# A change to a kernel

A Trainium2 kernel in raw Bass. Each change is traced through the code before it is run; then its result is given, and at the end why.

## The inputs

The reference program's inputs, by name, type and shape:

~~~text
L0_attn_x: float32 [4, 1024, 128]
L0_attn_Wqkv_w: float32 [384, 128]
L0_attn_Wqkv_b: float32 [384]
L0_attn_gn_w: float32 [128]
L0_attn_gn_b: float32 [128]
L0_attn_out_w: float32 [128, 128]
L0_attn_out_b: float32 [128]
L0_ffn_router_w: float32 [16, 128]
L0_ffn_bias: float32 [16]
L0_ffn_gate_w: float32 [16, 128, 128]
L0_ffn_up_w: float32 [16, 128, 128]
L0_ffn_down_w: float32 [16, 128, 128]
L0_ffn_sh_gate_w: float32 [128, 256]
L0_ffn_sh_up_w: float32 [128, 256]
L0_ffn_sh_down_w: float32 [256, 128]
~~~

## The kernel

This version passes the check below. Parts that the changes do not touch are left out, as marked.

~~~python
from contextlib import ExitStack
import concourse.bass as bass
from concourse import mybir
F32 = mybir.dt.float32
F32R = mybir.dt.float32r
ALU = mybir.AluOpType
ACT = mybir.ActivationFunctionType
AX = mybir.AxisListType
P = 128
HEAD = 4
EPS = 1e-5
GROUPS, PER_GROUP = 4, 4
TOP_GROUPS, TOP_K = 2, 4
ROUTED_SCALE = 2.5
SHARED = 2
BLOCK = 512
TILES = BLOCK // P
NEAR_ZERO = 2.0 ** -24
TAKEN = -2.0 ** 126
FIRSTS = (3.0e38, 2.5e38, 2.0e38, 1.5e38)
def macaron_kernel(nc, x, Wqkv_w, Wqkv_b, gn_w, gn_b, out_w, out_b, router_w, bias,
                   gate_w, up_w, down_w, sh_gate_w, sh_up_w, sh_down_w, out):
    BATCH, SEQ, D = x.shape
    E = router_w.shape[0]
    UNITS = SHARED + E
    PAIR = 2 * UNITS
    BT = SEQ // P
    NBLK = BATCH * SEQ // BLOCK
    STEPS = 2 * NBLK
    PAIRS = STEPS // 2
    LAST = PAIRS - 1
    ATT0, ATT1 = 2, BATCH + 2
    LAG = 4
    TS = 2
    SLOTS = 4
    ESEM = 4
    CSEM = 2
    AHEAD = 10
    ROUTE_OPS = 20
    CONSTS = 11
    IDENT_AT = 4
    ATT_OPS = 20
    assert D == P and BT * P == SEQ and NBLK == 2 * BATCH and E == GROUPS * PER_GROUP
    x_v = x.rearrange("b (p j) d -> b p j d", j=BT)
    out_v = out.rearrange("b (p h j) d -> b h p j d", h=2, j=TILES)
    ctx = ExitStack()
    with ctx:
        def sb(name, shape, dt=F32):
            return ctx.enter_context(nc.sbuf_tensor(name, shape, dt))
        def pb(name):
            return ctx.enter_context(nc.psum_tensor(name, [P, 512], F32))
        def sem(name):
            return ctx.enter_context(nc.semaphore(name))
        X = sb("X", [P, BATCH * BT, P])
        W_in = sb("W_in", [P, UNITS, 3, P])
        W_hi = sb("W_hi", [P, UNITS, 3, P], F32R)
        W_lo = sb("W_lo", [P, UNITS, 3, P], F32R)
        XT = sb("XT", [P, BLOCK])
        XT_hi = sb("XT_hi", [P, 2, BLOCK], F32R)
        XT_lo = sb("XT_lo", [P, 2, BLOCK], F32R)
        S = sb("S", [P, 2, BLOCK])
        T = sb("T", [P, TS, BLOCK])
        A = sb("A", [P, SLOTS, BLOCK])
        A_hi = sb("A_hi", [P, SLOTS, BLOCK], F32R)
        A_lo = sb("A_lo", [P, SLOTS, BLOCK], F32R)
        CB = sb("CB", [P, E, BLOCK])
        YT = sb("YT", [P, BLOCK])
        bst = sb("bst", [P, TILES, 6])
        parts = sb("parts", [P, 5, TILES])
        nmean = sb("nmean", [P, TILES])
        vareps = sb("vareps", [P, TILES])
        rstd = sb("rstd", [P, TILES])
        shift = sb("shift", [P, TILES])
        XN = sb("XN", [P, TILES, P])
        lg = sb("lg", [P, TILES, E])
        near = sb("near", [P, TILES, E])
        sil = sb("sil", [P, TILES, E])
        rcl = sb("rcl", [P, TILES, E])
        score = sb("score", [P, TILES, E])
        sel = sb("sel", [P, TILES, E])
        hi2 = sb("hi2", [P, TILES * GROUPS, 2])
        pairs3 = sb("pairs3", [P, TILES * GROUPS, 3])
        gsc = sb("gsc", [P, TILES, GROUPS])
# ... lines 84 to 95 left out
        CT = sb("CT", [E * TILES, P])
# ... lines 97 to 100 left out
        before = sb("before", [P, TILES, GROUPS, GROUPS])
# ... lines 102 to 104 left out
        RT = sb("RT", [P, E])
# ... lines 106 to 124 left out
        XA = sb("XA", [P, BT, P + 1])
        XAT = sb("XAT", [P, BT, P])
        GS = sb("GS", [P, P + 1])
# ... lines 128 to 135 left out
        AT = sb("AT", [P, P + 1])
# ... lines 137 to 159 left out
        combT = nc.dram_tensor("combT", [STEPS, E, BLOCK], F32, kind="Internal").ap()
# ... lines 161 to 175 left out
        logits_done, silu_route, route_seq = sem("logits_done"), sem("silu_route"), sem("route_seq")
# ... lines 177 to 188 left out
        def gate_left(step, w):
            if w < SHARED:
                return silu_done, UNITS * step + w + 1
            return gate_weighted, E * step + w - SHARED + 1
        @block.sync
        def _(sp):
# ... lines 195 to 211 left out
            for dst, src in ((Wq[:, 0:P], Wqkv_w[0:P]),
# ... lines 213 to 221 left out
                sp.dma_start(dst, src).then_inc(small_in, 16)
            def spread_weights(t, first):
                sp.wait_ge(ct_ready, t + 1)
                sp.dma_start(combT[bass.ds(t, 1)].rearrange("o e (j p) -> (o e j) p", p=P),
                             CT[:, :]).then_inc(ct_stored, 16)
                sp.wait_ge(ct_stored, 16 * (t + 1))
                for g in range(E // CSEM):
                    if not first:
                        sp.wait_ge(gate_weighted, E * (t - 1) + (g + 1) * CSEM)
                    src = combT[bass.ds(t, 1), g * CSEM:(g + 1) * CSEM, :]
                    sp.dma_start(CB[:, g * CSEM:(g + 1) * CSEM, :],
                                 src.broadcast_to([P, CSEM, BLOCK])).then_inc(cb_in[g], 16)
            def store(t):
                sp.wait_ge(x_updated, t + 1)
                blk = t - NBLK
                dst = out_v[bass.ds(blk // 2, 1), bass.ds(blk % 2, 1)]
                sp.dma_start(dst.rearrange("b h p j d -> (b h p) j d"),
                             X[:, bass.ds(blk * TILES, TILES), :]).then_inc(stored, 16)
# ... lines 240 to 248 left out
        def _(pool):
            def split_low(unit):
                pool.wait_ge(w_hi_done, unit + 1)
                pool.tensor_tensor(W_lo[:, unit, :, :], W_in[:, unit, :, :],
                                   W_hi[:, unit, :, :].bitcast(F32),
                                   ALU.subtract).then_inc(w_lo_done, 1)
            def split_activations(n, slot):
                pool.wait_ge(high_done, n + 1)
                pool.tensor_tensor(A_lo[:, slot, :], A[:, slot, :], A_hi[:, slot, :].bitcast(F32),
                                   ALU.subtract).then_inc(low_done, 1)
            def step_rstd(t):
                pool.wait_ge(stats_seq, 4 * (t + 1))
                pool.tensor_tensor(rstd[:, :], vareps[:, :], half[:, 0:TILES],
                                   ALU.pow).then_inc(rstd_ready, 1)
                pool.wait_ge(rstd_ready, 2 * t + 1)
                pool.tensor_tensor(shift[:, :], nmean[:, :], rstd[:, :], ALU.mult).then_inc(rstd_ready, 1)
            def next_low(t, q):
                pool.wait_ge(xt_hi_ready, t + 1)
                pool.tensor_tensor(XT_lo[:, q, :], XT[:, :], XT_hi[:, q, :].bitcast(F32),
                                   ALU.subtract).then_inc(xt_lo_ready, 1)
# ... lines 269 to 272 left out
            pool.affine_select(out=ident[:, :], in_=ident[:, :], compare_op=ALU.not_equal, fill=1.0,
                               base=0, pattern=[[-1, P]], channel_multiplier=1).then_inc(const_seq, 1)
            step_rstd(0)
            pool.memset(before[:, :, :, :], 1.0).then_inc(const_seq, 1)
# ... lines 277 to 280 left out
            pool.affine_select(out=before[:, :, :, :], in_=before[:, :, :, :], compare_op=ALU.is_ge,
                               fill=0.0, base=-1, pattern=[[0, TILES], [1, GROUPS], [-1, GROUPS]],
                               channel_multiplier=0).then_inc(const_seq, 1)
            heads = blk1[:, :].rearrange("p (h c) -> p h c", c=HEAD)
            pool.affine_select(out=heads, in_=heads, compare_op=ALU.is_ge, fill=0.0, base=0,
                               pattern=[[-HEAD, P // HEAD], [0, HEAD]],
                               channel_multiplier=1).then_inc(const_seq, 1)
            pool.wait_ge(const_seq, 10)
            pool.affine_select(out=heads, in_=heads, compare_op=ALU.is_ge, fill=0.0, base=HEAD - 1,
                               pattern=[[HEAD, P // HEAD], [0, HEAD]],
                               channel_multiplier=-1).then_inc(const_seq, 1)
            def pair(p, first, attention, last):
                n = PAIR * p
                for u in range(PAIR):
                    w, s = u % UNITS, u // UNITS
                    early = first and s == 0
                    if early and u < 3:
                        split_low(2 * SHARED + 2 * u)
                        split_low(2 * SHARED + 2 * u + 1)
                    if early and w == 1:
                        step_rstd(1)
                    if w == 13 and not last:
                        step_rstd(2 * p + s + 2)
                    if w == (7 if early else 1) and not (last and s == 1):
                        next_low(2 * p + s + 1, (s + 1) % 2)
                    if attention and u == 3:
                        pool.wait_ge(att_seq, ATT_OPS * (p - ATT0) + 4)
                        pool.tensor_tensor(arstd[:, :], avar[:, :], half[:, :],
                                           ALU.pow).then_inc(att_pow, 1)
                        pool.wait_ge(att_pow, 3 * (p - ATT0) + 1)
                        pool.tensor_tensor(ashift[:, :], anmean[:, :], arstd[:, :],
                                           ALU.mult).then_inc(att_pow, 1)
                    if attention and u == 27:
                        pool.wait_ge(att_seq, ATT_OPS * (p - ATT0) + 15)
                        pool.tensor_tensor(grstd[:, :], gvar[:, :], half[:, 0:1],
                                           ALU.pow).then_inc(att_pow, 1)
                    if not (first and u == 0):
                        split_activations(n + u - 1, (u - 1) % SLOTS)
            for unit in range(2 * SHARED):
                split_low(unit)
            pool.wait_ge(route_seq, ROUTE_OPS)
            pair(0, True, False, False)
            for p in range(1, ATT0):
# ... lines 324 to 331 left out
        def _(pe):
            def product(dst, hi_w, lo_w, hi_x, lo_x, start, stop):
                pe.matmul(dst, hi_w, hi_x, start=start, stop=False)
                pe.matmul(dst, lo_w, hi_x, start=False, stop=False)
                return pe.matmul(dst, hi_w, lo_x, start=False, stop=stop)
            def down(n, u, t):
                w = u % UNITS
                if w == 0 and not (isinstance(t, int) and t == 0):
                    pe.wait_ge(y_copied, t)
                pe.wait_ge(low_done, n + u + 1)
                product(yP[:, :], W_hi[:, w, 2, :], W_lo[:, w, 2, :], A_hi[:, u % SLOTS, :],
                        A_lo[:, u % SLOTS, :], w == 0, w == UNITS - 1).then_inc(down_done, 1)
            def transpose_back(t):
                pe.wait_ge(y_copied, t + 1)
                for j in range(TILES):
                    mm = pe.transpose(backP[:, j * P:(j + 1) * P], YT[:, j * P:(j + 1) * P], ident[:, :])
                mm.then_inc(y_back, 1)
            def transpose_next(t):
                pe.wait_ge(xn_ready, 2 * (t + 1))
                if not (isinstance(t, int) and t == 0):
                    pe.wait_ge(ct_ready, t)
                for j in range(TILES):
                    mm = pe.transpose(prepP[:, j * P:(j + 1) * P], XN[:, j, :], ident[:, :])
                mm.then_inc(xt_done, 1)
            def logits(t):
                pe.wait_ge(xt_ready, t + 1)
                for j in range(TILES):
                    mm = pe.matmul(prepP[:, j * E:(j + 1) * E], XT[:, j * P:(j + 1) * P], RT[:, :],
                                   start=True, stop=True)
                mm.then_inc(logits_done, 1)
            def transpose_weights(t):
                pe.wait_ge(route_seq, ROUTE_OPS * (t + 1))
                pe.transpose(prepP[:, 0:P], comb[:, :], ident[:, :]).then_inc(ct_done, 1)
            def attention_stage(u, b):
# ... lines 366 to 372 left out
                if u in (9, 12):
                    g = (u - 9) // 3
                    if g == 0:
                        pe.wait_ge(x_updated, 2 * (b + ATT0))
                    else:
                        pe.wait_ge(att_act, 6 * b + 2)
                    for j in range(TILES):
# ... lines 380 to 417 left out
                            mm = pe.matmul(bank[:, j * P:(j + 1) * P], XAT[:, g * TILES + j, :], Bm[:, :],
                                           start=True, stop=True)
                        mm.then_inc(att_pe, 1)
            def pair(p, first, attention, last, after=False):
                n, t0 = PAIR * p, 2 * p
                for u in range(PAIR + (LAG if last else 0)):
                    w, s = u % UNITS, u // UNITS
                    if u < PAIR:
                        if first and u < UNITS:
                            if u < AHEAD:
                                pe.wait_ge(w_lo_done, u + 1)
                            else:
                                pe.wait_ge(w_lo_late, u + 1 - AHEAD)
                        if w == 0:
                            pe.wait_ge(xt_lo_ready, t0 + s + 1)
                        left = gate_left(t0 + (u - 2) // UNITS, (u - 2) % UNITS)
                        for i, (dst, done, left) in enumerate(((gateP[u % 2], gate_done, left),
                                                               (upP[u % 2], up_done, (mul_done, n + u - 1)))):
                            if not (first and u < 2):
                                pe.wait_ge(*left)
                            product(dst[:, :], W_hi[:, w, i, :], W_lo[:, w, i, :], XT_hi[:, s, :],
                                    XT_lo[:, s, :], True, True).then_inc(done, 1)
                    if not (first and u < LAG):
                        down(n, u - LAG, t0 + (u - LAG) // UNITS)
                    if w == 6 and not (first and s == 0):
                        if attention and s == 1:
                            pe.wait_ge(att_act, 6 * (p - ATT0) + 3)
                        if s == 0 and after:
                            pe.wait_ge(attended, 2 * (p - ATT0 + 1))
                        transpose_back(t0 + s - 1)
                    if first and u == 1:
                        transpose_weights(0)
                    if first and u == 6:
                        pe.wait_ge(small_in, 16 * 10)
                        for i, matrix in enumerate((Wk_in, Wv_in, Wo_in)):
                            mm = pe.transpose(attP[:, i * P:(i + 1) * P], matrix[:, :], ident[:, :])
                        mm.then_inc(setup_psum, 1)
                    early = first and s == 0
                    if early and w == 5:
                        transpose_next(1)
                    if not (last and s >= 1):
                        if w == (7 if early else 1):
                            logits(t0 + s + 1)
                        if w == (16 if early else 11):
                            transpose_weights(t0 + s + 1)
                    if w == 17 and not last:
                        transpose_next(t0 + s + 2)
                    if attention:
                        attention_stage(u, p - ATT0)
            pe.wait_ge(const_seq, IDENT_AT)
            pe.wait_ge(router_in, 16)
            pe.transpose(attP[:, 3 * P:3 * P + E], R_in[:, :], ident[0:E, 0:E]).then_inc(setup_psum, 1)
            transpose_next(0)
            pe.wait_ge(setup_sb, 1)
            logits(0)
            pair(0, True, False, False)
            for p in range(1, ATT0):
                pair(p, False, False, False)
            with pe.Fori(ATT0, ATT1) as p:
                pair(p, False, True, False, True)
            for p in range(ATT1, LAST):
                pair(p, False, False, False, p == ATT1)
            pair(LAST, False, False, True)
            transpose_back(STEPS - 1)
        @block.scalar
        def _(act):
            def split_high(unit):
                if unit == 0:
                    act.wait_ge(w_in[0], 48)
                if unit >= SHARED and (unit - SHARED) % ESEM == 0:
                    act.wait_ge(w_in[1 + (unit - SHARED) // ESEM], 48)
                act.copy(W_hi[:, unit, :, :], W_in[:, unit, :, :]).then_inc(w_hi_done, 1)
            def copy_y(t):
                act.wait_ge(down_done, UNITS * (t + 1))
                act.copy(YT[:, :], yP[:, :]).then_inc(y_copied, 1)
            def normalise(t, blk, part):
                act.wait_ge(rstd_ready, 2 * (t + 1))
                for j in range(part * TILES // 2, (part + 1) * TILES // 2):
                    ins = act.activation(XN[:, j, :], X[:, bass.ds(blk * TILES + j, 1), :]
                                         .rearrange("p o d -> p (o d)"), ACT.Identity,
                                         scale=rstd[:, j:j + 1], bias=shift[:, j:j + 1])
                ins.then_inc(xn_ready, 1)
            def next_high(t, q):
                act.wait_ge(xt_ready, t + 1)
                act.copy(XT_hi[:, q, :], XT[:, :]).then_inc(xt_hi_ready, 1)
            def route_silu(t):
                act.wait_ge(route_seq, ROUTE_OPS * t + 2)
                act.activation(sil[:, :, :], lg[:, :, :], ACT.Silu).then_inc(silu_route, 1)
            def copy_weights(t):
                act.wait_ge(ct_done, t + 1)
                if not (isinstance(t, int) and t == 0):
                    act.wait_ge(ct_stored, 16 * t)
                act.copy(CT[:, :], prepP[0:E * TILES, 0:P]).then_inc(ct_ready, 1)
# ... lines 511 to 528 left out
                    act.wait_ge(att_pe, 12 * b + 6)
                    act.copy(AT[:, :], attP[:, 0:P + 1]).then_inc(att_act, 1)
                    act.copy(Am[:, :], attP[:, 2 * P:3 * P]).then_inc(att_act, 1)
                if u == 32:
                    act.wait_ge(att_pe, 12 * b + 10)
                    act.copy(Bm[:, :], attP[:, 0:P]).then_inc(att_act, 1)
            def pair(p, first, attention, last):
                n, t0 = PAIR * p, 2 * p
                for u in range(PAIR + (LAG + 1 if last else 0)):
                    w, s = u % UNITS, u // UNITS
                    if w == LAG and not (first and s == 0):
                        copy_y(t0 + s - 1)
                    if u < PAIR:
                        act.wait_ge(gate_done, n + u + 1)
                        if w < SHARED:
                            if not (first and u < 2):
                                act.wait_ge(mul_done, n + u - 1)
                            dst = S[:, u % 2, :]
                        else:
                            dst = gateP[u % 2][:, :]
                        act.activation(dst, gateP[u % 2][:, :], ACT.Silu).then_inc(silu_done, 1)
                    if first and u == 1:
                        copy_weights(0)
                    if first and u == 7:
                        act.wait_ge(setup_psum, 2)
                        for i, matrix in enumerate((WkT, WvT, WoT)):
                            act.copy(matrix[:, :], attP[:, i * P:(i + 1) * P]).then_inc(setup_sb, 1)
                    if first and u + AHEAD < UNITS:
                        split_high(u + AHEAD)
                    if u <= PAIR and not (first and u == 0):
                        v = u - 1
                        act.wait_ge(mul_done, n + v + 1)
                        if not (first and v < SLOTS):
                            act.wait_ge(down_done, n + v + 1 - SLOTS)
                        act.copy(A_hi[:, v % SLOTS, :], A[:, v % SLOTS, :]).then_inc(high_done, 1)
                    early = first and s == 0
                    if early and w in (2, 3):
                        normalise(1, 1, w - 2)
                    if not (last and s >= 1):
                        if w == (6 if early else 0):
                            next_high(t0 + s + 1, (s + 1) % 2)
                        if w == (9 if early else 3):
                            route_silu(t0 + s + 1)
                        if w == (17 if early else 12):
                            copy_weights(t0 + s + 1)
                    if w in (14, 16) and not last:
                        normalise(t0 + s + 2, 2 * ((p + 1) % BATCH) + s, w // 2 - 7)
                    if attention:
                        attention_stage(u, p - ATT0)
            act.wait_ge(const_seq, 2)
            act.activation(warm[:, :], half[:, 0:1], ACT.Silu)
            normalise(0, 0, 0)
            normalise(0, 0, 1)
            act.wait_ge(setup_psum, 1)
            act.copy(RT[:, :], attP[:, 3 * P:3 * P + E]).then_inc(setup_sb, 1)
            next_high(0, 0)
            for unit in range(SHARED):
                split_high(unit)
            route_silu(0)
            for unit in range(SHARED, AHEAD):
                split_high(unit)
            pair(0, True, False, False)
            for p in range(1, ATT0):
                pair(p, False, False, False)
            with act.Fori(ATT0, ATT1) as p:
                pair(p, False, True, False)
            for p in range(ATT1, LAST):
                pair(p, False, False, False)
            pair(LAST, False, False, True)
        @block.vector
        def _(dve):
            def merge_stats(seq, base, halves, nmean_out, var_out, tmp):
                dve.wait_ge(seq, base + 1)
                dve.tensor_tensor(tmp[:, 0, :], halves[:, :, 1], halves[:, :, 4], ALU.add)
                dve.tensor_tensor(tmp[:, 1, :], halves[:, :, 1], halves[:, :, 4], ALU.subtract)
                dve.tensor_tensor(tmp[:, 2, :], halves[:, :, 2], halves[:, :, 5], ALU.add).then_inc(seq, 1)
                dve.wait_ge(seq, base + 2)
                dve.tensor_scalar(nmean_out, tmp[:, 0, :], -0.5, None, ALU.mult)
                dve.scalar_tensor_tensor(tmp[:, 3, :], tmp[:, 1, :], 0.25, tmp[:, 1, :], ALU.mult, ALU.mult)
                dve.tensor_scalar(tmp[:, 4, :], tmp[:, 2, :], 1.0 / P, EPS, ALU.mult,
                                  ALU.add).then_inc(seq, 1)
                dve.wait_ge(seq, base + 3)
                dve.tensor_tensor(var_out, tmp[:, 3, :], tmp[:, 4, :], ALU.add).then_inc(seq, 1)
            def split_low(unit):
                dve.wait_ge(w_hi_done, unit + 1)
                dve.tensor_tensor(W_lo[:, unit, :, :], W_in[:, unit, :, :],
                                  W_hi[:, unit, :, :].bitcast(F32), ALU.subtract).then_inc(w_lo_late, 1)
            def stats(t, blk):
                for j in range(TILES):
                    ins = dve.bn_stats(bst[:, j, :], X[:, bass.ds(blk * TILES + j, 1), :]
                                       .rearrange("p o d -> p (o d)"))
                ins.then_inc(stats_seq, 1)
                merge_stats(stats_seq, 4 * t, bst, nmean[:, :], vareps[:, :], parts)
            def next_full(t):
                dve.wait_ge(xt_done, t + 1)
                if not (isinstance(t, int) and t == 0):
                    dve.wait_ge(xt_lo_ready, t)
                dve.tensor_copy(XT[:, :], prepP[:, :]).then_inc(xt_ready, 1)
            G16 = TILES * GROUPS
            comb_v = comb[:, 0:E * TILES].rearrange("p (e j) -> p j e", j=TILES)
            def route(t, part):
                base = ROUTE_OPS * t
                sel4 = sel[:, :, :].rearrange("p t (g i) -> p (t g) i", i=PER_GROUP)
                if part == 0:
                    dve.wait_ge(logits_done, t + 1)
                    flat = prepP[:, 0:TILES * E]
                    near_f = near[:, :, :].rearrange("p t e -> p (t e)")
                    dve.tensor_scalar(near_f, flat, 1.0, 1.0, ALU.add,
                                      ALU.is_equal).then_inc(route_seq, 1)
                    dve.wait_ge(route_seq, base + 1)
                    dve.scalar_tensor_tensor(lg[:, :, :].rearrange("p t e -> p (t e)"), near_f, NEAR_ZERO,
                                             flat, ALU.mult, ALU.add).then_inc(route_seq, 1)
                    dve.wait_ge(route_seq, base + 2)
                    dve.reciprocal(rcl[:, :, :], lg[:, :, :]).then_inc(route_seq, 1)
                if part == 1:
                    dve.wait_ge(silu_route, t + 1)
                    dve.wait_ge(route_seq, base + 3)
                    dve.tensor_tensor(score[:, :, :], sil[:, :, :], rcl[:, :, :],
                                      ALU.mult).then_inc(route_seq, 1)
                    dve.wait_ge(route_seq, base + 4)
                    dve.tensor_tensor(sel[:, :, :], score[:, :, :],
                                      ebias[:, :].unsqueeze(1).broadcast_to([P, TILES, E]), ALU.add).then_inc(route_seq, 1)
                if part == 2:
                    dve.wait_ge(route_seq, base + 5)
                    dve.tensor_tensor(hi2[:, :, :], sel4[:, :, 0:2], sel4[:, :, 2:4],
                                      ALU.max).then_inc(route_seq, 1)
                    dve.tensor_tensor(pairs3[:, :, 0:2], sel4[:, :, 0:2], sel4[:, :, 2:4],
                                      ALU.add).then_inc(route_seq, 1)
                    dve.wait_ge(route_seq, base + 6)
                    dve.tensor_tensor(pairs3[:, :, 2], hi2[:, :, 0], hi2[:, :, 1],
                                      ALU.add).then_inc(route_seq, 1)
                    dve.wait_ge(route_seq, base + 8)
                    dve.tensor_reduce(gsc[:, :, :].rearrange("p t g -> p (t g)"), pairs3[:, :, :],
                                      AX.X, ALU.max).then_inc(route_seq, 1)
                if part == 3:
                    dve.wait_ge(route_seq, base + 9)
                    other = gsc[:, :, :].unsqueeze(2).broadcast_to([P, TILES, GROUPS, GROUPS])
                    own = gsc[:, :, :].unsqueeze(3).broadcast_to([P, TILES, GROUPS, GROUPS])
                    dve.tensor_tensor(ahead[:, :, :, 0, :], other, own, ALU.is_gt).then_inc(route_seq, 1)
                    dve.tensor_tensor(eq[:, :, :, :], other, own, ALU.is_equal).then_inc(route_seq, 1)
                    dve.wait_ge(route_seq, base + 11)
                    dve.tensor_tensor(ahead[:, :, :, 1, :], eq[:, :, :, :], before[:, :, :, :],
                                      ALU.mult).then_inc(route_seq, 1)
                    dve.wait_ge(route_seq, base + 12)
                    dve.tensor_reduce(grank[:, :], ahead[:, :, :, :, :].rearrange("p t g a h -> p (t g) (a h)"),
                                      AX.X, ALU.add).then_inc(route_seq, 1)
                if part == 4:
                    dve.wait_ge(route_seq, base + 13)
                    dve.tensor_scalar(gmask[:, :], grank[:, :], float(TOP_GROUPS), None,
                                      ALU.is_lt).then_inc(route_seq, 1)
                    dve.wait_ge(route_seq, base + 14)
                    gm = gmask[:, :].unsqueeze(2).broadcast_to([P, G16, PER_GROUP])
                    pk = picked[:, :, :].rearrange("p t (g i) -> p (t g) i", i=PER_GROUP)
                    dve.tensor_tensor(pk, sel4, gm, ALU.mult).then_inc(route_seq, 1)
                    dve.wait_ge(route_seq, base + 15)
                    gm = gmask[:, :].rearrange("p (t g) -> p t g", g=GROUPS).unsqueeze(3)
                    gm = gm.broadcast_to([P, TILES, GROUPS, PER_GROUP])
                    pk = picked[:, :, :].rearrange("p t (g i) -> p t g i", i=PER_GROUP)
                    mk = masked[:, :, 8 - TOP_K:].rearrange("p t (g i) -> p t g i", i=PER_GROUP)
                    dve.scalar_tensor_tensor(mk, gm, -1.0, pk, ALU.add, ALU.add).then_inc(route_seq, 1)
                if part == 5:
                    for j in range(TILES):
                        ins = dve.max(top8[:, j, :], masked[:, j, :])
                    ins.then_inc(route_seq, 1)
                if part == 6:
                    for j in range(TILES):
                        ins = dve.match_replace(left8[:, j, :], top8[:, j, :], masked[:, j, :], TAKEN)
                    ins.then_inc(route_seq, 1)
                if part == 7:
                    dve.wait_ge(route_seq, base + 18)
                    dve.scalar_tensor_tensor(wsel[:, :, :], left8[:, :, 8 - TOP_K:], TAKEN, score[:, :, :],
                                             ALU.is_equal, ALU.mult).then_inc(route_seq, 1)
                    dve.wait_ge(route_seq, base + 19)
                    dve.tensor_reduce(wsum[:, :], wsel[:, :, :], AX.X, ALU.add).then_inc(norm_seq, 1)
                    dve.wait_ge(norm_seq, 3 * t + 1)
                    dve.tensor_scalar(wsum[:, :], wsum[:, :], 1e-20, None, ALU.add).then_inc(norm_seq, 1)
                    dve.wait_ge(norm_seq, 3 * t + 2)
                    dve.reciprocal(wrec[:, :], wsum[:, :]).then_inc(norm_seq, 1)
                    dve.wait_ge(norm_seq, 3 * t + 3)
                    rec = wrec[:, :].unsqueeze(2).broadcast_to([P, TILES, E])
                    dve.scalar_tensor_tensor(comb_v, wsel[:, :, :], ROUTED_SCALE, rec,
                                             ALU.mult, ALU.mult).then_inc(route_seq, 1)
            def residual(t, blk):
                dve.wait_ge(y_back, t + 1)
                xb = X[:, bass.ds(blk * TILES, TILES), :].rearrange("p j d -> p (j d)")
                dve.scalar_tensor_tensor(xb, backP[:, :], 0.5, xb, ALU.mult,
                                         ALU.add).then_inc(x_updated, 1)
            def attention_stage(u, b):
                v = ATT_OPS * b
                if u < 3:
                    if u == 0:
                        dve.wait_ge(x_updated, 2 * b + 2)
                    for j in range(3 * u, min(3 * u + 3, BT)):
                        ins = dve.bn_stats(ast[:, j, :], X[:, bass.ds(b * BT + j, 1), :]
                                           .rearrange("p o d -> p (o d)"))
                    if u == 2:
                        ins.then_inc(att_seq, 1)
                        merge_stats(att_seq, v, ast, anmean[:, :], avar[:, :], aparts)
                if u == 11:
                    dve.wait_ge(att_act, 6 * b + 1)
                    dve.tensor_scalar(s_row[:, :], ones[:, :], GS[:, P:P + 1], None,
                                      ALU.mult).then_inc(att_seq, 1)
                    dve.tensor_scalar(Gc[:, P:P + 1], GS[:, P:P + 1], 1.0 / SEQ, None, ALU.mult)
                    dve.tensor_scalar(nmu[:, :], GS[:, P:P + 1], -1.0 / SEQ / SEQ, None, ALU.mult)
                    dve.tensor_scalar(Gn[:, :], GS[:, 0:P], 1.0 / SEQ, None, ALU.mult).then_inc(att_seq, 1)
                if u == 14:
                    dve.wait_ge(att_pe, 12 * b + 4)
                    dve.wait_ge(att_seq, v + 6)
                    dve.scalar_tensor_tensor(P1[:, :], bvb[:, :], GS[:, P:P + 1], attP[:, 0:P],
                                             ALU.mult, ALU.add)
                    dve.scalar_tensor_tensor(rv[:, :], bvb[:, :], float(SEQ), attP[:, P:2 * P],
                                             ALU.mult, ALU.add).then_inc(att_seq, 1)
# ... lines 741 to 765 left out
                    dve.wait_ge(att_pe, 12 * b + 9)
                    dve.tensor_scalar(gvar[:, :], attP[:, 3 * P:3 * P + 1], EPS, None,
                                      ALU.add).then_inc(att_seq, 1)
                if u == 29:
                    dve.wait_ge(att_pow, 3 * b + 3)
                    dve.tensor_tensor(gsc1[:, :], grstd[:, :], gw[:, :], ALU.mult).then_inc(att_seq, 1)
                    dve.wait_ge(att_seq, v + 16)
                    dve.tensor_tensor(gms[:, :], gmean[:, :], gsc1[:, :], ALU.mult)
                    dve.tensor_scalar(ATs[:, :], AT[:, 0:P], gsc1[:, :], None, ALU.mult).then_inc(att_seq, 1)
                    dve.wait_ge(att_seq, v + 17)
                    dve.tensor_tensor(gsh[:, :], gb[:, :], gms[:, :], ALU.subtract).then_inc(att_seq, 1)
                    dve.wait_ge(att_seq, v + 18)
                    dve.scalar_tensor_tensor(z1[:, :], AT[:, P:P + 1], gsc1[:, :], gsh[:, :],
                                             ALU.mult, ALU.add).then_inc(z_ready, 1)
                    dve.wait_ge(z_ready, b + 1)
                    dve.tensor_scalar(zb[:, :], ones[:, :], z1[:, :], None, ALU.mult).then_inc(att_seq, 1)
                if u == 33:
                    dve.wait_ge(att_pe, 12 * b + 10)
                    dve.wait_ge(att_act, 6 * b + 6)
                    dve.tensor_tensor(brow[:, :], attP[:, P:2 * P], bob[:, :], ALU.add).then_inc(att_seq, 1)
                if u == 34:
                    dve.wait_ge(att_seq, v + 20)
                    for g in range(BT // TILES):
                        xb = X[:, bass.ds(b * BT + g * TILES, TILES), :]
                        dve.tensor_tensor(xb, xb, brow[:, :].unsqueeze(1).broadcast_to([P, TILES, P]),
                                          ALU.add).then_inc(row_added, 1)
                if u == 35:
                    for g, bank in enumerate((attP, backP)):
                        xb = X[:, bass.ds(b * BT + g * TILES, TILES), :].rearrange("p j d -> p (j d)")
                        dve.wait_ge(att_pe, 12 * b + 11 + g)
                        dve.wait_ge(row_added, 2 * b + 1 + g)
                        dve.tensor_tensor(xb, bank[:, :], xb, ALU.add).then_inc(attended, 1)
            def weight(t, u, w):
                e = w - SHARED
                if e % CSEM == 0:
                    dve.wait_ge(cb_in[e // CSEM], 16 * (t + 1))
                dve.tensor_tensor(T[:, u % TS, :], gateP[u % 2][:, :], CB[:, e, :],
                                  ALU.mult).then_inc(gate_weighted, 1)
            def pair(p, first, attention, last):
                n, t0 = PAIR * p, 2 * p
                for u in range(PAIR):
                    w, s = u % UNITS, u // UNITS
                    early = first and s == 0
                    if w in ((13, 14) if early else (7, 8)) and not (last and s == 1):
                        dve.wait_ge(route_seq, ROUTE_OPS * (t0 + s + 1) + (16 if w in (7, 13) else 17))
                    dve.wait_ge(silu_done, n + u + 1)
                    if w < SHARED:
                        gated = S[:, u % 2, :]
                    else:
                        weight(t0 + s, u, w)
                        gated = T[:, u % TS, :]
                        dve.wait_ge(gate_weighted, E * (t0 + s) + w - SHARED + 1)
                    dve.wait_ge(up_done, n + u + 1)
                    if not (first and u < SLOTS):
                        dve.wait_ge(low_done, n + u + 1 - SLOTS)
                    dve.tensor_tensor(A[:, u % SLOTS, :], upP[u % 2][:, :], gated,
                                      ALU.mult).then_inc(mul_done, 1)
                    if w == 7 and not (first and s == 0):
                        residual(t0 + s - 1, 2 * ((p - 1 + s) % BATCH) + (1 - s))
                    if early and w == 0:
                        dve.wait_ge(x_second, 16)
                        stats(1, 1)
                    if not (last and s == 1):
                        at = 6 if early else 0
                        if w == at:
                            next_full(t0 + s + 1)
                        if at + 2 <= w < at + 10:
                            route(t0 + s + 1, w - at - 2)
                    if w == 12 and not last:
                        if early:
                            dve.wait_ge(x_rest, 16 * (BATCH - 1))
                        dve.wait_ge(mul_done, n + u + 1)
                        stats(t0 + s + 2, 2 * ((p + 1) % BATCH) + s)
                    if first and u + AHEAD < UNITS:
                        split_low(u + AHEAD)
                    if first and u == PAIR - 1:
                        dve.tensor_scalar(blkm[:, :], blk1[:, :], 1.0 / HEAD, None,
                                          ALU.mult).then_inc(attended, 2)
                    if attention:
                        attention_stage(u, p - ATT0)
            dve.memset(comb[:, :], 0.0)
            for i, first_value in enumerate(FIRSTS):
                dve.memset(masked[:, :, i], first_value)
            dve.wait_ge(x_first, 16)
            stats(0, 0)
            next_full(0)
            dve.wait_ge(xt_hi_ready, 1)
            dve.tensor_tensor(XT_lo[:, 0, :], XT[:, :], XT_hi[:, 0, :].bitcast(F32),
                              ALU.subtract).then_inc(xt_lo_ready, 1)
            dve.wait_ge(ebias_in, 16)
            dve.wait_ge(const_seq, CONSTS)
            for part in range(8):
                if part in (5, 6):
                    dve.wait_ge(route_seq, 16 if part == 5 else 17)
                route(0, part)
            pair(0, True, False, False)
            for p in range(1, ATT0):
                pair(p, False, False, False)
            with dve.Fori(ATT0, ATT1) as p:
                pair(p, False, True, False)
            for p in range(ATT1, LAST):
                pair(p, False, False, False)
            pair(LAST, False, False, True)
            residual(STEPS - 1, NBLK - 1)
_INS = ["L0_attn_x", "L0_attn_Wqkv_w", "L0_attn_Wqkv_b", "L0_attn_gn_w", "L0_attn_gn_b",
        "L0_attn_out_w", "L0_attn_out_b", "L0_ffn_router_w", "L0_ffn_bias", "L0_ffn_gate_w",
        "L0_ffn_up_w", "L0_ffn_down_w", "L0_ffn_sh_gate_w", "L0_ffn_sh_up_w", "L0_ffn_sh_down_w"]
_OUTS = [((4, 1024, 128), "float32")]
def kernel(**inputs):
    import numpy as _np
    import concourse.bacc as _bacc
    from concourse import mybir as _mybir
    from concourse.bass_utils import run_bass_kernel_spmd as _run
    nc = _bacc.Bacc("TRN2", target_bir_lowering=False, num_devices=1)
    arrays, args = {}, []
    for name in _INS:
        a = _np.ascontiguousarray(inputs[name])
        arrays[f"in_{name}_dram"] = a
        args.append(nc.dram_tensor(f"in_{name}_dram", a.shape, _mybir.dt.from_np(a.dtype), kind="ExternalInput").ap())
    for i, (shape, dtype) in enumerate(_OUTS):
        dt = _mybir.dt.from_np(_np.dtype(dtype))
        args.append(nc.dram_tensor(f"out_{i}_dram", shape, dt, kind="ExternalOutput").ap())
    macaron_kernel(nc, *args)
    r = _run(nc, [arrays], core_ids=[0])
    got = tuple(r.results[0][f"out_{i}_dram"] for i in range(len(_OUTS)))
    return got[0]
~~~

## The check

Each version is built for the chip and then run in the instruction-level simulator with its race detector on. The run must end, and the outputs must be finite and agree with the reference within bounds. A version can fail by a data race, a semaphore race, a deadlock, NaN or inf, wrong values, a read of memory that it has not written, or a refusal by the build. The simulator fills memory that was never written with NaN and refuses most reads of bytes that still belong to an earlier tile.

## Change 1, to the kernel above

~~~diff
--- before.py
+++ after.py
@@ -458,8 +458,10 @@
                     if not (last and s >= 1):
                         if w == (7 if early else 1):
                             logits(t0 + s + 1)
-                        if w == (16 if early else 11):
+                        if w == 13 and not early:
                             transpose_weights(t0 + s + 1)
+                    if early and w == 17:
+                        transpose_weights(1)
                     if w == 17 and not last:
                         transpose_next(t0 + s + 2)
                     if attention:
@@ -569,8 +571,10 @@
                             next_high(t0 + s + 1, (s + 1) % 2)
                         if w == (9 if early else 3):
                             route_silu(t0 + s + 1)
-                        if w == (17 if early else 12):
+                        if w == 14 and not early:
                             copy_weights(t0 + s + 1)
+                    if first and u == UNITS:
+                        copy_weights(1)
                     if w in (14, 16) and not last:
                         normalise(t0 + s + 2, 2 * ((p + 1) % BATCH) + s, w // 2 - 7)
                     if attention:
@@ -638,9 +642,10 @@
                     dve.wait_ge(route_seq, base + 1)
                     dve.scalar_tensor_tensor(lg[:, :, :].rearrange("p t e -> p (t e)"), near_f, NEAR_ZERO,
                                              flat, ALU.mult, ALU.add).then_inc(route_seq, 1)
+                if part == 1:
                     dve.wait_ge(route_seq, base + 2)
                     dve.reciprocal(rcl[:, :, :], lg[:, :, :]).then_inc(route_seq, 1)
-                if part == 1:
+                if part == 2:
                     dve.wait_ge(silu_route, t + 1)
                     dve.wait_ge(route_seq, base + 3)
                     dve.tensor_tensor(score[:, :, :], sil[:, :, :], rcl[:, :, :],
@@ -648,34 +653,35 @@
                     dve.wait_ge(route_seq, base + 4)
                     dve.tensor_tensor(sel[:, :, :], score[:, :, :],
                                       ebias[:, :].unsqueeze(1).broadcast_to([P, TILES, E]), ALU.add).then_inc(route_seq, 1)
-                if part == 2:
+                if part == 3:
                     dve.wait_ge(route_seq, base + 5)
                     dve.tensor_tensor(hi2[:, :, :], sel4[:, :, 0:2], sel4[:, :, 2:4],
                                       ALU.max).then_inc(route_seq, 1)
                     dve.tensor_tensor(pairs3[:, :, 0:2], sel4[:, :, 0:2], sel4[:, :, 2:4],
                                       ALU.add).then_inc(route_seq, 1)
-                    dve.wait_ge(route_seq, base + 6)
+                if part == 4:
+                    dve.wait_ge(route_seq, base + 7)
                     dve.tensor_tensor(pairs3[:, :, 2], hi2[:, :, 0], hi2[:, :, 1],
                                       ALU.add).then_inc(route_seq, 1)
                     dve.wait_ge(route_seq, base + 8)
                     dve.tensor_reduce(gsc[:, :, :].rearrange("p t g -> p (t g)"), pairs3[:, :, :],
                                       AX.X, ALU.max).then_inc(route_seq, 1)
-                if part == 3:
                     dve.wait_ge(route_seq, base + 9)
                     other = gsc[:, :, :].unsqueeze(2).broadcast_to([P, TILES, GROUPS, GROUPS])
                     own = gsc[:, :, :].unsqueeze(3).broadcast_to([P, TILES, GROUPS, GROUPS])
                     dve.tensor_tensor(ahead[:, :, :, 0, :], other, own, ALU.is_gt).then_inc(route_seq, 1)
                     dve.tensor_tensor(eq[:, :, :, :], other, own, ALU.is_equal).then_inc(route_seq, 1)
+                if part == 5:
                     dve.wait_ge(route_seq, base + 11)
                     dve.tensor_tensor(ahead[:, :, :, 1, :], eq[:, :, :, :], before[:, :, :, :],
                                       ALU.mult).then_inc(route_seq, 1)
                     dve.wait_ge(route_seq, base + 12)
                     dve.tensor_reduce(grank[:, :], ahead[:, :, :, :, :].rearrange("p t g a h -> p (t g) (a h)"),
                                       AX.X, ALU.add).then_inc(route_seq, 1)
-                if part == 4:
                     dve.wait_ge(route_seq, base + 13)
                     dve.tensor_scalar(gmask[:, :], grank[:, :], float(TOP_GROUPS), None,
                                       ALU.is_lt).then_inc(route_seq, 1)
+                if part == 6:
                     dve.wait_ge(route_seq, base + 14)
                     gm = gmask[:, :].unsqueeze(2).broadcast_to([P, G16, PER_GROUP])
                     pk = picked[:, :, :].rearrange("p t (g i) -> p (t g) i", i=PER_GROUP)
@@ -686,15 +692,15 @@
                     pk = picked[:, :, :].rearrange("p t (g i) -> p t g i", i=PER_GROUP)
                     mk = masked[:, :, 8 - TOP_K:].rearrange("p t (g i) -> p t g i", i=PER_GROUP)
                     dve.scalar_tensor_tensor(mk, gm, -1.0, pk, ALU.add, ALU.add).then_inc(route_seq, 1)
-                if part == 5:
+                if part == 7:
                     for j in range(TILES):
                         ins = dve.max(top8[:, j, :], masked[:, j, :])
                     ins.then_inc(route_seq, 1)
-                if part == 6:
+                if part == 8:
                     for j in range(TILES):
                         ins = dve.match_replace(left8[:, j, :], top8[:, j, :], masked[:, j, :], TAKEN)
                     ins.then_inc(route_seq, 1)
-                if part == 7:
+                if part == 9:
                     dve.wait_ge(route_seq, base + 18)
                     dve.scalar_tensor_tensor(wsel[:, :, :], left8[:, :, 8 - TOP_K:], TAKEN, score[:, :, :],
                                              ALU.is_equal, ALU.mult).then_inc(route_seq, 1)
@@ -806,8 +812,8 @@
                 for u in range(PAIR):
                     w, s = u % UNITS, u // UNITS
                     early = first and s == 0
-                    if w in ((13, 14) if early else (7, 8)) and not (last and s == 1):
-                        dve.wait_ge(route_seq, ROUTE_OPS * (t0 + s + 1) + (16 if w in (7, 13) else 17))
+                    if w in ((15, 16) if early else (9, 10)) and not (last and s == 1):
+                        dve.wait_ge(route_seq, ROUTE_OPS * (t0 + s + 1) + (16 if w in (9, 15) else 17))
                     dve.wait_ge(silu_done, n + u + 1)
                     if w < SHARED:
                         gated = S[:, u % 2, :]
@@ -829,7 +835,7 @@
                         at = 6 if early else 0
                         if w == at:
                             next_full(t0 + s + 1)
-                        if at + 2 <= w < at + 10:
+                        if at + 2 <= w < at + 12:
                             route(t0 + s + 1, w - at - 2)
                     if w == 12 and not last:
                         if early:
@@ -854,9 +860,9 @@
                               ALU.subtract).then_inc(xt_lo_ready, 1)
             dve.wait_ge(ebias_in, 16)
             dve.wait_ge(const_seq, CONSTS)
-            for part in range(8):
-                if part in (5, 6):
-                    dve.wait_ge(route_seq, 16 if part == 5 else 17)
+            for part in range(10):
+                if part in (7, 8):
+                    dve.wait_ge(route_seq, 16 if part == 7 else 17)
                 route(0, part)
             pair(0, True, False, False)
             for p in range(1, ATT0):
~~~

### Trace

**Step 1. The hunks, in order.** UNITS = 2 + 16 = 18, PAIR = 36, LAG = 4, AHEAD = 10.
- PE `pair`: `transpose_weights(t0 + s + 1)` moves from w 11 to w 13 when not early. The early call becomes `if early and w == 17: transpose_weights(1)`, was w 16. Touches prepP[:, 0:P], comb, route_seq, ct_done.
- ACT `pair`: `copy_weights` moves from w 12 to w 14 when not early. The early call becomes `if first and u == UNITS: copy_weights(1)`, was w 17. Touches CT, prepP, ct_done, ct_stored, ct_ready.
- DVE `route`: the same operations are cut into ten parts, 0 to 9, instead of eight. One wait rises from base + 6 to base + 7. Touches route_seq and the routing tiles.
- DVE `pair`: the guards before max and match_replace move to w 9, 10 (early 15, 16), and the route window becomes `at + 2 <= w < at + 12`.
- DVE prologue: `range(10)`, with guards at parts 7 and 8.

No tile, shape or operand is new.

**Step 2. Route parts and counts.** The increments keep their program order: 1 near, 2 lg, 3 rcl, 4 score, 5 sel, 6 hi2, 7 pairs3[0:2], 8 pairs3[2], 9 gsc, 10 and 11 ahead and eq, 12 ahead[:, :, :, 1, :], 13 grank, 14 gmask, 15 picked, 16 masked, 17 top8, 18 left8, 19 wsel, 20 comb. This matches ROUTE_OPS = 20.

Part 1 now begins with `dve.wait_ge(route_seq, base + 2)` and then the reciprocal, so lg is complete. Part 2 waits for base + 3 and silu_route. Part 4's base + 7 is met by part 3's second increment, and the new number is stronger than base + 6. Part 5's base + 11 follows part 4. No wait was dropped in the cut.

**Step 3. Does the guard still precede max and match_replace?** Those two parts carry no wait inside. In a middle step at = 0, so part 7 is at w = 9 and part 8 at w = 10; the guard is `16 if w in (9, 15) else 17`. In the early step at = 6, so part 7 is at w = 15 and part 8 at w = 16. The guard is at the top of the same iteration. In the prologue, parts 7 and 8 wait for 16 and 17. This closes on the line `if w in ((15, 16) if early else (9, 10)) and not (last and s == 1):`.

**Step 4. Early step of DVE.** next_full(1) is at w 6 and the parts run at w 8 to 17, so comb for t = 1 is written at u = 17, after the multiply of unit 17. That multiply needs up_done 18 and silu_done 18. PE issues the products of unit 17 at the head of its u = 17, ahead of the transpose. ACT's `route_silu(1)` at w 9 waits route_seq 22, reached by part 0 at DVE w 8, and part 2 is at w 10. The early comb can be produced.

**Step 5. PE at first, u = 17.** The order of the body is: products of unit 17, `down` of unit 13, then
`if early and w == 17: transpose_weights(1)`, which waits route_seq 40 and increments ct_done to 2. By step 4 that wait can be met.

Next comes `if w == 17 and not last: transpose_next(t0 + s + 2)`, that is `transpose_next(2)`. It waits xn_ready 6, then, t being nonzero, `pe.wait_ge(ct_ready, t)`, which is ct_ready >= 2.

xn_ready 6 comes from ACT's `normalise` at w 14 and 16 of this step, after two increments each for steps 0 and 1, so it arrives. ct_ready is incremented by `copy_weights`: `copy_weights(0)` at ACT u = 1 makes it 1, and `copy_weights(1)` makes it 2. Question: can ACT reach `copy_weights(1)` while PE stands here?

**Step 6. ACT at first, u = 17 and u = 18.** At u = 17 it waits gate_done 18, which PE's unit 17 products give, and goes on. No copy_weights remains at u = 17, as `w == 14 and not early` is false there. At u = 18 (w = 0, s = 1) the order is:
- `act.wait_ge(gate_done, n + u + 1)`, which is gate_done >= 19;
- the Silu of unit 18;
- later in the same body, `if first and u == UNITS: copy_weights(1)`.

gate_done's nineteenth increment is from the gate product of unit 18, which PE issues at its u = 18, behind `transpose_next(2)` in its own program.

So PE at u = 17 waits for ct_ready 2, which ACT gives only after gate_done 19, which PE gives only after u = 17. The cycle is closed. A semaphore wait holds the waiting engine's later instructions: each engine has its own instruction stream, as the Trainium skill's architecture page states, and the overview of PE's queue allows only LDWEIGHTS to be pulled ahead, with MATMULs in program order. The unit 18 matmul therefore cannot slip past.

**Step 7. Could another increment free it?** In the printed lines ct_ready is raised only in `act.copy(CT[:, :], prepP[0:E * TILES, 0:P]).then_inc(ct_ready, 1)`. gate_done is raised only by PE's products in `pair`. Parts of ACT's attention_stage are left out, but it is called only under `if attention:`, which is False in pair 0. The SP queue waits on ct_ready in `spread_weights(1)` and does not raise it. In the kernel before the change the copy stood at ACT u = 17, behind the wait for gate_done 18, which PE had already issued; the added unit of delay removes that.

**Step 8. The later steps, briefly.** In a middle step comb is written at DVE w 11, transposed at PE w 13 and copied at ACT w 14. That ACT iteration needs gate_done for w 14, which PE issues before its w 17 `transpose_next`, so no cycle exists there. In pair 0 with s = 1, step 2 goes through w 13 and 14 and is not copied twice. In the last pair, s = 1 is excluded on PE and ACT by `not (last and s >= 1)`. prepP is still handed from logits to transpose_weights through route_seq and from copy to transpose_next through ct_ready, so no race appears there.

**Step 9. Weighing.** One fault stands: the PE and ACT cycle at the boundary of the first and second steps. It involves no data value and no timing, so it is met on every schedule, before any output is stored. The route re-cut and the steady-state shifts hold. The forecast is a hang: PE stopped on ct_ready 2, ACT on gate_done 19, and DVE then on silu_done for unit 18.

Verdict before the run: it deadlocks (chance of passing: 2 in 100).

### Result

The version deadlocked.

~~~text
DeadlockException: Deadlock detected!
simulate(): machine quiescent with 25 timeline(s) still parked — deadlock:
  core 0 I-1112: parked on SemWait { wait: SyncWait { sync_type: semaphore, id: 142, ant_name: Some("ct_ready"), wait_mode: sem_ge_imm, wait_value: Some(2), wait_reg: None }, receive_overhead_ns: 29 }
  core 0 I-3658: parked on SemWait { wait: SyncWait { sync_type: semaphore, id: 117, ant_name: Some("gate_done"), wait_mode: sem_ge_imm, wait_value: Some(19), wait_reg: None }, receive_overhead_ns: 4 }
  core 0 I-374: parked on SemWait { wait: SyncWait { sync_type: semaphore, id: 123, ant_name: Some("high_done"), wait_mode: sem_ge_imm, wait_value: Some(18), wait_reg: None }, receive_overhead_ns: 35 }
[cut]
~~~

## Trying a fix

Step 6 found this fault: PE is parked on ct_ready 2, ACT on gate_done 19, and Pool's high_done 18 follows from ACT's stop. The message is cut after these. A repair must put `copy_weights(1)` ahead of ACT's wait for unit 18; the early PE and DVE places can stay.

~~~diff
--- before.py
+++ after.py
@@ -574,5 +574,5 @@
                         if w == 14 and not early:
                             copy_weights(t0 + s + 1)
-                    if first and u == UNITS:
+                    if first and u == UNITS - 1:
                         copy_weights(1)
                     if w in (14, 16) and not last:
~~~

At u = 17 the copy needs ct_done 2, hence route_seq 40 from DVE part 9. That part follows the multiply of unit 17, whose silu_done 18 and up_done 18 precede the copy and the transpose. low_done 14 needs only earlier ACT work. CT's reuse still waits for ct_stored 16, and no count changes. The risk is a fault in the recut routes or a left-out line that the deadlock hid; both look unlikely. Chance of passing: 93 in 100.

The patched version passed the check.

The pass confirms that the cycle is gone and that the check finds no other fault in the patched version; the patched version was not run on a chip. The patch cures the fault and gives up only the early copy's delay past unit 17.

The cause's "must" is too strong, but moving PE's `transpose_next(2)` behind the unit 18 products would not be enough alone. At u = 18 ACT runs `next_high(2)` ahead of `copy_weights(1)`. Its xt_ready 3 comes from DVE's `next_full(2)`, whose xt_done 3 comes from `transpose_next(2)`, which waits for that copy. The copy would also have to go ahead of `next_high(2)`. The patch removes this second ring too, since its copy stands at u = 17. The forecast's "only earlier ACT work" is false: `low_done` is raised by Pool, after DVE's `mul_done`.

## Why change 1 failed

The rule is that each engine takes its waits in the program order of its own instruction stream, as the Trainium skill's architecture page has it, so no wait may depend on work placed behind it in a closed ring. Before the change, the early copy's trip on ACT began with a wait that PE's already issued products met. The same program would hang a chip (not run): the Trainium skill's page on hangs names unsatisfiable semaphore waits as a cause.

The trace in hindsight. The forecast of a hang was right and by the real cause. Steps 5 and 6 decided it and hold; the message prints both values. Recounted, xn_ready 6, route_seq 22 and 40, the twenty route increments, and `down` of unit 13 at u = 17 hold too.

Step 7 limited its claim on `ct_ready` to the printed lines and to what calls the left-out ones; the deadlock shows that no left-out line supplied the missing increment. Step 9's clause on DVE and silu_done for unit 18 follows from the code, but the printed part of the message does not show it. Step 9's "One fault stands" missed the second ring, through `next_high(2)` and `transpose_next(2)`, which the first one hid. Step 8's finding on the steady state fits the pass of the patched version, which keeps w 13 and 14 there.

To carry over. When a copy that releases a buffer is moved by one loop trip on one engine, write down every wait that now stands ahead of it, at the head of the new trip and later in its body, and check that neither the wait's producer nor anything that producer needs stands behind a wait for that same copy.
